# A change to a kernel

A Trainium2 kernel in raw Bass for eight cores. Each change is traced through the code before it is run; then its result is given, and at the end why.

## The inputs

From the reference program:

~~~python
kernel_name = 'mk_adaln_d1_jaxref_2048_7e5292'
~~~

The reference program's inputs, by name, type and shape, before any split over the cores:

~~~text
L0_attn_x: float32 [8, 2048, 2048]
L0_attn_Wq: float32 [2048, 2048]
L0_attn_Wk: float32 [2048, 512]
L0_attn_Wv: float32 [2048, 512]
L0_attn_Wo: float32 [2048, 2048]
L0_ffn_gate_w: float32 [2048, 6144]
L0_ffn_up_w: float32 [2048, 6144]
L0_ffn_down_w: float32 [6144, 2048]
L0_ffn_gate_scale: float32 [6144]
L0_ffn_up_scale: float32 [6144]
L0_ffn_down_scale: float32 [2048]
L0_c: float32 [8, 2048]
L0_wmod: float32 [2048, 12288]
~~~

## The kernel

This version passes the check below. Parts that the changes do not touch are left out, as marked.

~~~python
import math
from contextlib import ExitStack
import numpy as np
import concourse.bass as bass
import concourse.mybir as mybir
from concourse.bass_utils import run_bass_kernel_spmd
F32 = mybir.dt.float32
BF16 = mybir.dt.bfloat16
F8 = mybir.dt.float8e4
AF = mybir.ActivationFunctionType
ALU = mybir.AluOpType
AX = mybir.AxisListType
D = 2048
T = 2048
NK = 16
H, HK, HD = 16, 4, 128
I = 6144
NM = 48
EPS = 1e-5
QSCALE = 1.0 / math.sqrt(HD)
BIG = 1e30
SA, CA, GA_, SB, CB, GB_ = range(6)
_CACHE = {}
MODS = [(v, s) for s in range(4) for v in (SB, CB)]
MOD_STEP = [0, 1, 2, 3, 4, 5, 7, 8]
WB_SEQ = [["wv"] + [("m",) + MODS[i] for i in range(6)] + ["wq2"]
# ... lines 27 to 30 left out
    def put(tiles, first, slots):
        n = 16 * len(tiles)
        for i in range(n):
            sl = plan[first + i * slots // n]
            tile, kc = tiles[i // 16], i % 16
            if sl and sl[-1][0] == tile:
                sl[-1][2] = kc + 1
            else:
                sl.append([tile, kc, kc + 1])
# ... lines 40 to 48 left out
PLAN = attention_plan()
HEAD = ([("v", tc) for tc in range(8)]
# ... lines 51 to 53 left out
SA_BEHIND = {("k", 1, 1): 0, ("k", 1, 3): 1, ("v", 9): 2, ("v", 11): 3,
             ("k", 2, 1): 4, ("k", 2, 3): 5, ("v", 13): 6, ("v", 15): 7}
ROOTS = {("v", 1): (4,), ("v", 2): (5,), ("v", 3): (6, 7), ("k", 0, 0): (8,),
         ("k", 0, 1): (9,), ("k", 0, 2): (10,), ("k", 0, 3): (11,), ("v", 9): (12,), ("v", 10): (13,),
         ("v", 11): (14,), ("k", 2, 0): (15,)}
def dense_order():
    order = [("m", CA, s) for s in range(4)]
    for tile in HEAD:
        order.append(tile)
        if tile in SA_BEHIND:
            order.append(("sa", SA_BEHIND[tile]))
    order += [("b", 1), ("b", 0)] + [("q", 0, r) for r in range(4)]
    for sl in PLAN:
        order += [tile for tile, lo, hi in sl if hi == 16]
    order += [("wo", t) for t in range(4, 64)]
    return order
ORDER = dense_order()
IDX = {key: i for i, key in enumerate(ORDER)}
# ... lines 72 to 75 left out
STEPS = ["g1", "g5", "u1", "u5", "g6", "g2", "u6", "u2", "g7", "g3", "u7", "u3", "g4", "u4"]
NBLK = 4
PAIRS = 6
DOWNS = 8
# ... lines 80 to 97 left out
UNITS, SETS = ffn_plan()
GU_LOADS = [(0, R1), (1, RF), (2, R0), (3, R1), (4, R0), (5, R1)]
GU_LOADS += [(PAIRS * b + p, p % 2) for b in range(1, NBLK) for p in range(PAIRS)]
BLK = 2 * PAIRS + DOWNS
def first_down(b):
    return BLK * b + 2 * PAIRS
def set_units(z):
    own = [n for n, u in enumerate(UNITS) if u.get("z") == z]
    return own[0], own[-1]
def gu_landed(pair):
    slot = dict(GU_LOADS)[pair]
    own = [q for q, at in GU_LOADS if at == slot]
    return slot, 64 * (own.index(pair) + 1)
DR_AT = {(0, 1): 2, (0, 3): 3, (0, 5): 4, (0, 7): 5}
FIRST_AT = {(4, 1): 0, (4, 3): 1, (4, 5): 2, (4, 7): 3}
NEXT_AT = {(7, 1): 0, (7, 3): 1, (7, 5): 2, (7, 7): 3}
def step_done(n, name):
    return 14 * n + STEPS.index(name) + 1
LAST_DC = [0, 1, 2, 3, 8, 9, 10, 11, 4, 5, 6, 7, 12, 13, 14, 15]
GB_STEPS = [0, 10, 0, 10, 12, 10, 12, 10]
def gb_unit(i):
    n = 0
    while sum(GB_STEPS[:n + 1]) <= i:
        n += 1
    return n
GB_ROW = [gb_unit(16 * s + 15) + 1 for s in range(4)]
TD = {"T1": 2, "T2": 4, "T4": 6, "T3": 8, "t1": 11, "t2": 13, "t3": 15, "t4": 17}
def sf_count(b, d, i):
    return 28 * b + (4 * d + i if d < 4 else 16 + 3 * (d - 4) + i - 1)
TILES = ["11g", "11u", "22g", "12g", "22u", "12u", "21g", "21u"]
TILE_BANK = [0, 4, 3, 1, 7, 5, 2, 6]
TILE_TOK = [0, 2, 1, 0, 3, 2, 1, 3]
TILE_SLAB = [0, 0, 1, 1, 1, 1, 0, 0]
TILE_FREE = [("g", 1), ("u", 1), ("g", 2), ("g", 3), ("u", 2), ("u", 3), ("g", 4), ("u", 4)]
NSL = 262
def pos(b):
    return (b + 2) % 4
def key_blocks(qc):
    return min(qc + 1, 5)
def build():
    nc = bass.Bass("TRN2", target_bir_lowering=False)
    stack = ExitStack()
    def dram(name, shape, dtype, kind):
        return nc.dram_tensor(name, shape, dtype, kind=kind).ap()
# ... lines 142 to 148 left out
    gw = dram("gw", [24, 128, 4096], F32, "ExternalInput")
    uw = dram("uw", [24, 128, 4096], F32, "ExternalInput")
    dw = dram("dw", [2 * NBLK, 2, 128, 6, 1024], F32, "ExternalInput")
    c_p = dram("c_p", [128, 16], F32, "ExternalInput")
    gu_p = dram("gu_p", [128, 96], F32, "ExternalInput")
    ds_p = dram("ds_p", [1, D], F32, "ExternalInput")
    ident = dram("ident", [128, 128], F32, "ExternalInput")
    mask = dram("mask", [128, 2, 128], F32, "ExternalInput")
    yout = dram("y", [T, D], F32, "ExternalOutput")
    ssp = dram("ssp", [8, 128, 8, 512], BF16, "Internal")
    gbs = dram("gbs", [128, D], F32, "Internal")
    BASE, LIMIT = 16640, 229344
    def sb(name, shape, dtype, off):
        size = int(np.prod(shape[1:])) * mybir.dt.size(dtype)
        assert off % 32 == 0 and off + size <= LIMIT, (name, off, size)
        return nc.alloc_sbuf_tensor_at(name, shape, dtype, offset=off)
    O_S = BASE
    id_bf = sb("id_bf", [128, 128], BF16, O_S)
    s_mask = sb("s_mask", [128, 2, 128], BF16, O_S + 256)
# ... lines 168 to 185 left out
    O_C = O_S + 4608
# ... lines 187 to 189 left out
    O_H = O_C + 4096
# ... lines 191 to 197 left out
    O_A = O_H + 65536
    at = sb("at", [128, 4, 16, 512], BF16, O_A)
    O_K = O_A + 65536
# ... lines 201 to 205 left out
    O_B = O_K + 16384
# ... lines 207 to 209 left out
    O_Q = O_B + 32768
# ... lines 211 to 217 left out
    P_SB = O_A
    P_TL, P_TH = O_B + 24576, O_K
    h2b = [sb("h2b%d" % i, [128, 16, 512], BF16, off) for i, off in
           enumerate((O_B, O_Q, O_A + 32768, O_H + 49152))]
    s2_at = [sb("s2%d" % i, [128, 8, 512], BF16, off) for i, off in enumerate((P_S2, P_SB))]
    s3_at = [sb("s3%d" % i, [128, 8, 512], BF16, off) for i, off in enumerate((P_S3, P_SB + 8192))]
    s4_at = [sb("s4%d" % i, [128, 8, 512], BF16, off) for i, off in enumerate((P_S4, P_SB + 16384))]
# ... lines 225 to 242 left out
    yt = [(yt_lo, yt_hi)[i // 4][:, i % 4, :] for i in range(8)]
# ... lines 244 to 255 left out
    PSf = nc.alloc_psum_tensor("PSf", [128, 4096], F32)
    def bank(i, w=512):
        return PSf[:, 512 * i:512 * i + w]
    def sem(name):
        return stack.enter_context(nc.semaphore(name))
# ... lines 261 to 270 left out
    d_gs = sem("d_gs")
    d_gb = [sem("d_gb%d" % i) for i in range(4)]
    d_xr = [sem("d_xr%d" % i) for i in range(3)]
    d_x1 = [sem("d_x1%d" % i) for i in range(3)]
    d_gu = [sem("d_gu%d" % i) for i in range(3)]
    d_dr = [[sem("d_dr%d%d" % (i, k)) for k in range(2)] for i in range(2)]
    d_ds = sem("d_ds")
    d_sp = sem("d_sp")
    d_sr = [sem("d_sr%d" % i) for i in range(8)]
    d_y = [sem("d_y%d" % i) for i in range(8)]
    c_sil = sem("c_sil")
    dv = sem("dv")
    c_bf = sem("c_bf")
    ln_var = sem("ln_var")
    ln_sd = sem("ln_sd")
    ln_rs = sem("ln_rs")
    ln_xh = sem("ln_xh")
    ln_mm = sem("ln_mm")
    ln_ea = sem("ln_ea")
# ... lines 290 to 311 left out
    sa_ok = sem("sa_ok")
    tw_ok = sem("tw_ok")
    wp_mm = sem("wp_mm")
    wx_a = sem("wx_a")
    wx_d = sem("wx_d")
    fg = sem("fg")
    fu = sem("fu")
# ... lines 319 to 322 left out
    def slab(w, i):
        return w[i, :, :, :]
    def mod_slab(v, s):
        return wmod[4 * v + s - 4, :, :, :]
    def done(*tile):
        return IDX[tile] + 1
    def freed(e, *tile):
        t = IDX[tile]
        e.wait_ge(dt_fr[t % 2], t // 2 + 1)
    def landed(*what):
        key = what[0] if len(what) == 1 else what
        for slot in range(2):
            if key in WB_SEQ[slot]:
                return slot, 16 * (WB_SEQ[slot].index(key) + 1)
    def x1_landed(e):
        e.wait_ge(d_x1[0], 96)
        e.wait_ge(d_x1[1], 80)
        e.wait_ge(d_x1[2], 80)
    def sync_program(e):
        e.dma_start(cvec[:, :], c_p).then_inc(d_c, 16)
        e.dma_start(gsus[:, :], gu_p).then_inc(d_c, 16)
        for n in range(16):
            if n == 4:
                e.wait_ge(d_wb[0], 16)
            if n >= 4:
                e.wait_ge(ln_xh, n - 3)
            e.dma_start(xs[n % 4][:, :],
                        xin[n * 128:(n + 1) * 128, :]).then_inc(d_x[n % 4], 16)
        def load_x(tc):
            e.dma_start(x1c[tc % 3][:, :], xin[tc * 128:(tc + 1) * 128, :]
                        ).then_inc(d_xr[tc % 3], 16)
# ... lines 354 to 357 left out
        load_x(2)
        for tc in range(16):
            if 1 <= tc and tc + 2 < 16:
                e.wait_ge(d_x1[(tc - 1) % 3], 16 * ((tc - 1) // 3 + 1))
                e.wait_ge(ln_xh, 16 + tc)
                load_x(tc + 2)
            e.wait_ge(wo_x1, 4 * tc + 4)
            e.dma_start(yout[tc * 128:(tc + 1) * 128, :],
                        x1c[tc % 3][:, :]).then_inc(d_x1[tc % 3], 16)
        spills = [(sa_ok, 2, s2_at[0][:, :, :]), (sa_ok, 3, s3_at[0][:, :, :]),
                  (sa_ok, 4, s4_at[0][:, :, :]), (sa_ok, 7, s2_at[1][:, :, :]),
                  (sa_ok, 8, s3_at[1][:, :, :]), (sa_ok, 9, s4_at[1][:, :, :]),
                  (l2_ev, 48, h2b[2][:, 8:16, :]), (l2_ev, 64, h2b[3][:, 8:16, :])]
        def load_ds(s):
            e.dma_start(ds_b[:, :], ds_p[:, s * 512:(s + 1) * 512]
                        .partition_broadcast(128)).then_inc(d_ds, 16)
        def spill(i):
            ready, count, src = spills[i]
            e.wait_ge(ready, count)
            e.dma_start(ssp[i, :, :, :], src).then_inc(d_sp, 16)
        def refill(i):
            e.dma_start(spills[i][2], ssp[i, :, :, :]).then_inc(d_sr[i], 16)
        def load_gb(s):
            e.dma_start(gb[s][:, :], gbs[:, s * 512:(s + 1) * 512]).then_inc(d_gb[s], 16)
        e.wait_ge(dt_mm, done("wo", 63))
        load_ds(0)
        e.wait_ge(wp_mm, 14 * 2)
        for i in (0, 1, 2, 6, 7, 3, 4, 5):
            spill(i)
# ... lines 387 to 393 left out
        for b in range(NBLK):
            n0 = first_down(b)
            e.wait_ge(wp_mm, 14 * (n0 - 2))
            load_gb(0)
            e.wait_ge(wp_mm, step_done(n0 - 2, "u6"))
            load_gb(1)
            e.wait_ge(wp_mm, step_done(n0 - 1, "u3"))
            load_gb(2)
            e.wait_ge(wp_mm, step_done(n0 - 1, "u4"))
            load_gb(3)
            if b + 1 == NBLK:
                continue
            e.wait_ge(fu, 4 * (n0 + 4))
            refill(0)
            e.wait_ge(wp_mm, step_done(n0 + 7, "u6"))
            refill(1)
            e.wait_ge(wp_mm, step_done(n0 + 7, "u7"))
            refill(2)
            e.wait_ge(wp_mm, step_done(n0 + 7, "u3"))
            for i in (3, 4, 5):
                refill(i)
            for i in range(8):
                e.wait_ge(d_y[i], 128 * (b + 1))
                if i % 4 == 3:
                    refill(6 + i // 4)
        x1_landed(e)
        for i in range(8):
            e.wait_ge(d_y[i], 128 * NBLK)
    def gpsimd_program(e):
        e.dma_start(id_bf[:, :], ident).then_inc(d_k, 16)
        e.dma_start(s_mask[:, :, :], mask).then_inc(d_m, 16)
        def load_ca(s):
            e.dma_start(wa[s][:, :, :], mod_slab(CA, s)
                        ).then_inc(d_wa[s], 16)
        def load_sa(i):
            if i < 2:
                e.wait_ge(dt_mm, done("m", CA, 0))
            else:
                e.wait_ge(dt_mm, done("sa", i - 2))
            e.dma_start(sah[:, i % 2, :, :], slab(wsa, i)
                        ).then_inc(d_sah[i % 2], 16)
        def load_wb(slot, part):
            e.dma_start(wb[:, slot, :, :], part).then_inc(d_wb[slot], 16)
        def load_mod(v, s):
            load_wb(landed("m", v, s)[0], mod_slab(v, s))
# ... lines 439 to 443 left out
        for i in range(8):
            load_sa(i)
        e.wait_ge(ln_xh, 16)
        for i in range(2):
            e.dma_start(wq0[i][:, :, :], wq[0, :, 8 * i:8 * i + 8, :]
# ... lines 449 to 454 left out
        for g in range(1, 4):
            e.tensor_scalar(k_fm[g][:, :], k_fm[g][:, :], bias[:, 1, g:g + 1], None,
                            ALU.add).then_inc(kb_p, 1)
        for i in range(1, 3):
            e.wait_ge(dt_mm, done("m", *MODS[i - 1]))
# ... lines 460 to 473 left out
        for s in range(4):
# ... lines 475 to 478 left out
            e.dma_start(wos[:, s, :, :], slab(wo, s)).then_inc(d_wo[s], 16)
        def gu_piece(pair, j):
            slot = gu_landed(pair)[0]
            i, k = j // 2, j % 2
            w = (gw, uw)[i][pair, :, :].rearrange("p (c n) -> p c n", c=16)
            e.dma_start(gu8[slot][:, i, 8 * k:8 * k + 8, :],
                        w[:, 8 * k:8 * k + 8, :]).then_inc(d_gu[slot], 16)
        def load_gu(pair):
            for j in range(4):
                gu_piece(pair, j)
        def dr_piece(b, sp, j):
            k, c = j // 3, j % 3 * 2
            e.dma_start(dr[sp][k][:, c:c + 2, :], dw[2 * b + sp, k, :, c:c + 2, :]
                        ).then_inc(d_dr[sp][k], 16)
        def load_ws(j):
            if j >= 2:
                e.wait_ge(gb_st, 4 * (j - 1))
            s, k = j // 4, j % 4
            e.dma_start(ws[:, j % 2, :, :],
                        mod_slab(GB_, s)[:, 4 * k:4 * k + 4, :]).then_inc(d_ws[j % 2], 16)
        def add_tiles(b, d):
            n = first_down(b) + d
            for i in range(8):
                group, count = TILE_FREE[i]
                e.wait_ge(fg if group == "g" else fu, 4 * n + count)
                tok = 512 * (d % 4) + 128 * TILE_TOK[i]
                s = 2 * (d // 4) + TILE_SLAB[i]
                e.dma_start(yout[tok:tok + 128, s * 512:(s + 1) * 512], yt[i],
                            accum_op=ALU.add).then_inc(d_y[i], 16)
                if (d, i) in DR_AT:
                    dr_piece(b, 1, DR_AT[d, i])
                if (d, i) in FIRST_AT and b + 1 < NBLK:
                    gu_piece(PAIRS * (b + 1), FIRST_AT[d, i])
                if (d, i) in NEXT_AT and b + 1 < NBLK:
                    if NEXT_AT[d, i] == 0:
                        e.wait_ge(wp_mm, step_done(n, "u1"))
                    gu_piece(PAIRS * (b + 1) + 1, NEXT_AT[d, i])
        e.wait_ge(l2_mm, 48)
        load_gu(0)
        e.wait_ge(dt_mm, done("wo", 63))
        load_gu(1)
        load_ws(0)
        load_ws(1)
        e.wait_ge(ln_xh, 32)
        e.wait_ge(d_x1[0], 96)
        load_gu(2)
        loads = {4: [3], 6: [4], 8: [5]}
        ws_at = {}
        for j in range(2, 16):
            ws_at.setdefault(gb_unit(4 * j - 5), []).append(j)
        for n in range(1, 9):
            if n in loads:
                e.wait_ge(wp_mm, 14 * n)
                for q in loads[n]:
                    load_gu(q)
            for j in ws_at.get(n, ()):
                load_ws(j)
        e.wait_ge(d_sp, 128)
        x1_landed(e)
        for b in range(NBLK):
            n0 = first_down(b)
            if b > 0:
                for p in range(2, PAIRS):
                    e.wait_ge(wp_mm, 14 * (BLK * b + 2 * p - 2))
                    load_gu(PAIRS * b + p)
            e.wait_ge(wp_mm, 14 * (n0 - 2))
            for j in range(3):
                dr_piece(b, 0, j)
            e.wait_ge(wp_mm, step_done(n0 - 2, "u6"))
            for j in range(3, 6):
                dr_piece(b, 0, j)
            e.wait_ge(wp_mm, step_done(n0 - 1, "u3"))
            dr_piece(b, 1, 0)
            dr_piece(b, 1, 1)
            for i in range(8):
                if b > 0:
                    e.wait_ge(d_y[i], 128 * b)
            for d in range(DOWNS):
                add_tiles(b, d)
    def tensor_program(e):
        def four(dst, chunks, dc):
            for c in range(4):
                mm = e.transpose(dst.bitcast(BF16)[:, c * 128:(c + 1) * 128],
                                 chunks[c][:, dc * 128:(dc + 1) * 128], id_bf[:, :])
            return mm
        def ln1_tile(L):
            b, dc = LN1[L]
            if dc == 0:
                e.wait_ge(ln_xh, 4 * (b + 1))
            if L >= 4:
                e.wait_ge(ln_ea if L % 2 == 0 else ln_ed, L // 2 - 1)
            k = b % 2 * 4
            four(bank(L % 4), xh1[k:k + 4], dc).then_inc(ln_mm, 1)
        def ln2_tile(i, base):
            b, dc = i // 16, i % 16
            out = bank(base)
            if i >= 48:
                dc = LAST_DC[i - 48]
                out = out[:, i % 2 * 256:i % 2 * 256 + 256]
            if dc == 0:
                e.wait_ge(ln_xh, 20 + 4 * b)
            if 4 <= i < 48:
                e.wait_ge(l2_ev, i - 3)
            four(out, [xh2[b][:, c, :] for c in range(4)], dc
                 ).then_inc(l2_mm, 1)
        def columns(out, w, vec, n, lo=0, hi=16):
            for i in range(lo * n, hi * n):
                j, kc = i // 16, i % 16
                mm = e.matmul(out[:, j:j + 1], w[:, kc, j * 128:(j + 1) * 128],
                              vec[:, kc:kc + 1], start=(kc == 0), stop=(kc == 15))
            return mm
        def dense(tile, lo=0, hi=16):
# ... lines 591 to 607 left out
            elif tile[0] == "m":
                slot, count = landed(*tile)
                if lo == 0:
                    e.wait_ge(d_wb[slot], count)
                mm = columns(out, wb[:, slot], csilb, 4, lo, hi)
            elif tile[0] == "sa":
# ... lines 614 to 638 left out
            elif tile[0] == "q":
                j, r = tile[1:]
                g, tt = j // 4, j % 4
                if lo == 0 and r == 0:
# ... lines 643 to 646 left out
                    elif tt == 0:
                        slot, count = landed("wq%d" % g)
                        e.wait_ge(d_wb[slot], count)
                for kc in range(lo, hi):
                    w = wq0[kc // 8][:, kc % 8, :] if g == 0 else wb[:, g % 2, kc, :]
# ... lines 652 to 757 left out
        def fresh(b):
            e.matmul(bank(b), id_bf[:, :], h2b[0][:, 0, :], start=True, stop=True,
                     skip_group_check=True)
        def product(b, w, act, begin, end):
            last = len(w) - 1
            for kc in range(last + 1):
                mm = e.matmul(bank(b), w[kc], act[kc], start=(begin and kc == 0),
                              stop=(end and kc == last), skip_group_check=True)
            mm.then_inc(wp_mm, 1)
        def free_g(n, count):
            if n > 0:
                e.wait_ge(fg, 4 * (n - 1) + count)
        def free_u(n, count):
            if n > 0:
                e.wait_ge(fu, 4 * (n - 1) + count)
        def last_norm(n, visit):
            i = 48 + 8 * n + 2 * visit
            ln2_tile(i, visit % 2 * 4)
            ln2_tile(i + 1, visit % 2 * 4)
        def gate_up(n, z, b, p, t, first, last):
# ... lines 778 to 784 left out
            def raw(i, k, half):
                return [gu8[slot][:, i, 8 * k + c, 128 * half:128 * (half + 1)]
                        for c in range(8)]
            def summed(i):
                return [tw[i][:, c, :] for c in range(8)]
            def spare_ready(i):
                if p > 0:
                    return
                if b > 0:
                    e.wait_ge(d_sr[3 * t + i], 16 * b)
                else:
                    e.wait_ge(sa_ok, 2 + i if t == 0 else 7 + i)
            def refilled(i):
                if b > 0 and p == 0 and t == 1:
                    e.wait_ge(d_sr[6 + i], 16 * b)
            e.wait_ge(d_gu[slot], gu_landed(pair_)[1])
            if n == 0:
                e.wait_ge(l2_ev, 48)
                fresh(1)
                fresh(2)
            free_g(n, 1)
# ... lines 806 to 808 left out
            if b == 0 and p <= 1:
                e.wait_ge(sa_ok, 1 if t == 0 else 6)
            e.wait_ge(tw_ok, 8 * z + 1)
            free_g(n, 2)
# ... lines 813 to 828 left out
            if n == 2:
                e.wait_ge(sa_ok, 7)
            e.wait_ge(tw_ok, 8 * z + 3)
            e.wait_ge(wx_a, 6 * n + 1)
# ... lines 833 to 840 left out
            if n == 2:
                e.wait_ge(sa_ok, 8)
            e.wait_ge(tw_ok, 8 * z + 5)
            e.wait_ge(wx_a, 6 * n + 5)
            product(2, summed(4), s3, False, False)
            if n < 2:
                e.wait_ge(fg, 4 * n + 1)
                last_norm(n, 0)
            spare_ready(2)
            if n == 2:
                e.wait_ge(sa_ok, 9)
            e.wait_ge(wx_d, 4 * n + 1)
            product(1, raw(0, 1, 1), s4, False, True)
# ... lines 854 to 856 left out
            if n < 2:
                e.wait_ge(fu, 4 * n + 1)
                last_norm(n, 1)
            if n in GB_ROW:
                s = GB_ROW.index(n)
                e.wait_ge(one_ok, 1)
                e.wait_ge(gb_st, 16 * (s + 1))
                e.wait_ge(fg, 4 * n + 2)
                e.matmul(bank(3), ones[:, :], gacc[:, s % 2, :], start=True, stop=True,
                         skip_group_check=True).then_inc(gb_mm, 1)
# ... lines 867 to 881 left out
        def down(n, b, d, sp, u):
            def rows(k, tile):
                tok = 512 * u + 128 * tile
                return [fuse[:, 6 * k + c, tok:tok + 128] for c in range(6)]
            def part(k, half):
                return [dr[sp][k][:, c, 512 * half:512 * (half + 1)] for c in range(6)]
            def sums(k, group):
                return [sf[d % 2][k][:, c, group, :] for c in range(6)]
            whole = lambda a: [a[:, c, :] for c in range(6)]
# ... lines 891 to 897 left out
            def td_ready(i):
                e.wait_ge(td_ok, 17 * b + TD[names[i]])
            def sf_ready(i):
                e.wait_ge(sf_ok, sf_count(b, d, i))
            n0 = first_down(b)
            e.wait_ge(fu, 4 * (n0 - 1) if u < 2 else 4 * n0)
            e.wait_ge(d_dr[sp][0], 48 * (b + 1))
            free_g(n, 1)
# ... lines 906 to 942 left out
    def vector_program(e):
        own = [0]
        def mark(ins):
            own[0] += 1
            ins.then_inc(dv, 1)
        def settle():
            e.wait_ge(dv, own[0])
        def spread(n):
            settle()
            mark(e.bn_aggr(mv[:, n, :], bn[:, n % 2, :]))
            settle()
            e.tensor_scalar(vare[:, n:n + 1], mv[:, n, 1:2], EPS, None,
                            ALU.add).then_inc(ln_var, 1)
        def stats(n, tile):
            for i in range(4):
                mark(e.bn_stats(bn[:, n % 2, 6 * i:6 * i + 6],
                                tile[:, 512 * i:512 * (i + 1)]))
            spread(n)
        def inverse(n):
            e.wait_ge(ln_sd, n + 1)
            mark(e.reciprocal(rstd[:, n:n + 1], sd[:, n:n + 1]))
            settle()
        def ln1_chunk(n):
            e.wait_ge(d_x[n % 4], 16 * (n // 4 + 1))
            stats(n, xs[n % 4])
        def ln1_normal(n):
            inverse(n)
            if n in (8, 12):
                e.wait_ge(ln_mm, 16 if n == 8 else 32)
            e.tensor_scalar(xh1[n % 8][:, :], xs[n % 4][:, :], mv[:, n, 0:1],
                            rstd[:, n:n + 1], ALU.subtract,
                            ALU.mult).then_inc(ln_xh, 1)
        def ln1_evict(L):
            b, dc = LN1[L]
            e.wait_ge(ln_mm, L + 1)
            e.tensor_scalar(h[:, b, dc, :], bank(L % 4).bitcast(BF16)[:, 0:512],
                            modc[:, 1, dc:dc + 1], None, ALU.mult
                            ).then_inc(ln_ed, 1)
        def column_evict(tile, dst, plus=0.0):
            t = IDX[tile]
            e.wait_ge(dt_mm, t + 1)
            e.tensor_scalar(dst, bank(6 + t % 2, dst.shape[1]), plus, None,
                            ALU.add).then_inc(dt_fr[t % 2], 1)
        def mod_columns(v, s):
            dst = gac[:, 0, :] if v == GA_ else modc[:, {CA: 1, SB: 2, CB: 3}[v], :]
            column_evict(("m", v, s), dst[:, 4 * s:4 * s + 4],
                         1.0 if v in (CA, CB) else 0.0)
# ... lines 990 to 993 left out
        def ln1_block(b):
            ln1_chunk(4 * b)
            for n in range(4 * b, 4 * b + 4):
                if n % 4 < 3:
                    ln1_chunk(n + 1)
                ln1_normal(n)
# ... lines 1000 to 1033 left out
        def shift(b, dc):
            e.tensor_scalar(h[:, b, dc, :], h[:, b, dc, :], modc[:, 0, dc:dc + 1],
                            None, ALU.add).then_inc(hs_d, 1)
        for b in range(3):
            for dc in range(16):
                shift(b, dc)
        def q_evict(j, r):
            t = IDX["q", j, r]
            e.wait_ge(dt_mm, t + 1)
            e.tensor_scalar(q_fm[:, j % 2, r, :], bank(6 + t % 2), -QSCALE, None,
                            ALU.mult).then_inc(dt_fr[t % 2], 1)
        def gate_row(dst, src, sg):
            settle()
            mark(e.tensor_scalar(sg, src, 0.0, 2.0, ALU.is_ge, ALU.mult))
            settle()
            return e.scalar_tensor_tensor(dst, sg, 1.0, src, ALU.subtract, ALU.mult)
        def ga_gate():
            x, sg, a = (gac[:, i, :] for i in range(3))
            for s in range(4):
                freed(e, "m", GA_, s)
            mark(gate_row(a, x, sg))
            settle()
            mark(e.tensor_scalar(a, a, 0.25, None, ALU.max))
            settle()
            mark(e.scalar_tensor_tensor(a, sg, 1.0, a, ALU.subtract, ALU.mult))
            settle()
        def ga_diagonals(q):
            if q >= 2:
                e.wait_ge(dt_mm, done("row", q - 2))
            for kc in range(4):
                ins = e.tensor_scalar(gdi[:, q % 2, kc, :], id_bf[:, :],
                                      gac[:, 2, 4 * q + kc:4 * q + kc + 1], None,
                                      ALU.mult)
            ins.then_inc(ga_di, 1)
        def ga_evict(q):
            t = IDX["row", q]
            e.wait_ge(dt_mm, t + 1)
            e.tensor_scalar(ga_b[:, q * 512:(q + 1) * 512], bank(6 + t % 2), 0.0, None,
                            ALU.add).then_inc(dt_fr[t % 2], 1)
        def wo_evict(w):
            tc, s = w // 4, w % 4
# ... lines 1075 to 1083 left out
            if s == 0:
                e.wait_ge(d_xr[tc % 3], 16 * (tc // 3 + 1))
            e.tensor_tensor(x1, wot[:, w % 2, :], x1, ALU.add).then_inc(wo_x1, 1)
            e.wait_ge(wo_x1, w + 1)
            mark(e.bn_stats(bn[:, tc % 2, 6 * s:6 * s + 6], x1))
            if s == 3:
                spread(16 + tc)
        def ln2_scale(n):
            inverse(n)
            e.tensor_scalar(nmr[:, n:n + 1], mv[:, n, 0:1], rstd[:, n:n + 1], -1.0,
                            ALU.mult, ALU.mult).then_inc(ln_rs, 1)
# ... lines 1095 to 1098 left out
        e.tensor_scalar(k_fm[0][:, :], k_fm[0][:, :], bias[:, 1, 0:1], None,
                        ALU.add).then_inc(kb_d, 1)
        for r in range(4):
            q_evict(0, r)
        for m in range(NSL):
# ... lines 1104 to 1125 left out
            if m >= 7 and (m - 7) % 4 == 0 and m - 7 < 256:
# ... lines 1127 to 1129 left out
                e.tensor_scalar(
                    at[:, pos(qc // 4), 4 * g:4 * g + 4,
                       qc % 4 * 128:(qc % 4 + 1) * 128],
                    bank(5).rearrange("p (a b) -> p a b", a=4),
                    bias[:, 0, g:g + 1], None, ALU.add).then_inc(at_ae, 1)
            for tile, lo, hi in PLAN[m]:
                if hi < 16:
# ... lines 1137 to 1147 left out
        def halves(t, a=0, c=8):
            lo, hi = h2b[2 * t], h2b[2 * t + 1]
            return (lo[:, a:c, :], lo[:, 8 + a:8 + c, :], hi[:, a:c, :],
                    hi[:, 8 + a:8 + c, :])
        def s_one(t, a=0, c=8):
            a11, a12, a21, a22 = halves(t, a, c)
            e.tensor_tensor(a21, a21, a22, ALU.add).then_inc(sa_ok, 1)
        def s_two(t):
            e.wait_ge(sa_ok, 1 if t == 0 else 6)
            a11, a12, s1, a22 = halves(t)
            e.tensor_tensor(s2_at[t][:, :, :], s1, a11, ALU.subtract).then_inc(sa_ok, 1)
        def s_three(t):
            e.wait_ge(sa_ok, 2 if t == 0 else 7)
            a11, a12, s1, a22 = halves(t)
            e.tensor_tensor(s3_at[t][:, :, :], a22, s2_at[t][:, :, :], ALU.subtract
                            ).then_inc(sa_ok, 1)
        def s_four(t):
            a11, a12, s1, a22 = halves(t)
            e.tensor_tensor(s4_at[t][:, :, :], a12, s2_at[t][:, :, :], ALU.subtract
                            ).then_inc(sa_ok, 1)
        def weight_sum(z, i):
            pair_, slot = SETS[z]
            g = 8 * z + i
            r = gu8[slot]
            k = i % 2
            b11, b12 = r[:, k, 0:8, 0:128], r[:, k, 0:8, 128:256]
            b21, b22 = r[:, k, 8:16, 0:128], r[:, k, 8:16, 128:256]
            t = tw[i][:, :, :]
            if i < 2:
                e.wait_ge(d_gu[slot], gu_landed(pair_)[1])
            if i in (2, 3, 6, 7):
                e.wait_ge(tw_ok, g - 1 if i < 4 else g - 3)
            n = set_units(z)[0]
            if n > 0:
                step = ("g5", "u5", "g6", "u6", "g7", "u7", "g4", "u4")[i]
                if "d" in UNITS[n - 1]:
                    step = ("u4", "u4", "u4", "u5", "u4", "u4", "u4", "u4")[i]
                    if i < 3:
                        n -= 4
                    if i == 7:
                        e.wait_ge(fu, 4 * n)
                e.wait_ge(wp_mm, step_done(n - 1, step))
            if i < 2:
                ins = e.tensor_tensor(t, b12, b11, ALU.subtract)
            elif i < 4:
                ins = e.tensor_tensor(t, b22, tw[i - 2][:, :, :], ALU.subtract)
            elif i < 6:
                ins = e.tensor_tensor(t, b22, b12, ALU.subtract)
            else:
                ins = e.tensor_tensor(t, b21, tw[i - 4][:, :, :], ALU.subtract)
            ins.then_inc(tw_ok, 1)
        def plus_p5(n, i):
            e.wait_ge(wx_a, 6 * n + 5 + i)
            e.tensor_tensor(bank(1 + 4 * i), bank(1 + 4 * i), p5s[:, i, :],
                            ALU.add).then_inc(wx_d, 1)
        def corner(n, i):
            e.wait_ge(wp_mm, step_done(n, ("g7", "u7")[i]))
            e.tensor_tensor(bank(3 + 4 * i), bank(2 + 4 * i), p5s[:, i, :],
                            ALU.add).then_inc(wx_d, 1)
        def fuse_tile(n, k):
            unit = UNITS[n]
# ... lines 1209 to 1211 left out
            col = 1024 * unit["t"] + 512 * tt
            e.wait_ge(fg, 4 * n + k + 1)
            if step is None:
                e.wait_ge(wx_d, 4 * n + 4)
            else:
                e.wait_ge(wp_mm, step_done(n, step))
            e.scalar_tensor_tensor(
                fuse[:, m % 12, col:col + 512], bank(bk), gsus[:, 48 + m:49 + m],
                sy[:, k, :], ALU.mult, ALU.mult).then_inc(fu, 1)
        def down_sum(b, name, j):
            n0 = first_down(b)
# ... lines 1223 to 1229 left out
            free = {"T1": (n0 - 2, "u7"), "T2": (n0 - 2, "u3"), "T3": (n0 - 1, "u4"),
                    "T4": (n0 - 1, "u6"), "t1": (n0 - 1, "u6"), "t2": (n0 + 3, "u5"),
                    "t3": (n0 + 3, "u6"), "t4": (n0 + 3, "u7")}
            e.wait_ge(wp_mm, step_done(*free[name]))
            if name in ("T1", "t1"):
                e.wait_ge(d_dr[sp][0], 48 * (b + 1))
# ... lines 1236 to 1264 left out
        def down_rows(b, d, i):
# ... lines 1266 to 1271 left out
            two, three, four_ = (sf[d % 2][k][:, :, :, :] for k in range(3))
            e.wait_ge(fu, 4 * (n0 - 1) if u < 2 else 4 * n0)
            if i >= 2:
                if d >= 2:
                    e.wait_ge(wp_mm, step_done(n0 + d - 2, ("u6", "u7", "u3")[i - 2]))
                else:
                    e.wait_ge(wp_mm, step_done(n0 - 1, ("u6", "u6", "u7")[i - 2] if d == 0
                                               else "u3"))
            if i == 1:
# ... lines 1281 to 1289 left out
        def down_tile(b, d, i):
# ... lines 1291 to 1293 left out
                e.wait_ge(wx_d, 4 * n + (3 if i == 2 else 4))
            else:
                step = TILES[i][2] + {"11": "2", "12": "3", "21": "4"}[TILES[i][:2]]
                e.wait_ge(wp_mm, step_done(n, step))
            if d == 0:
                e.wait_ge(fg, 4 * n)
                e.wait_ge(d_sp, 128)
            if d % 4 == 0:
                e.wait_ge(d_gb[s], 16 * (b + 1))
            if 8 * b + d > 0:
                e.wait_ge(d_y[i], 16 * (8 * b + d))
            e.tensor_tensor(yt[i], bank(TILE_BANK[i]), gb[s][:, :], ALU.mult
                            ).then_inc(fg if TILES[i][2] == "g" else fu, 1)
        def gb_steps(n, slot):
            if n >= len(GB_STEPS):
                return
            first = sum(GB_STEPS[:n])
            for i in range(first + GB_STEPS[n] * slot // 4,
                           first + GB_STEPS[n] * (slot + 1) // 4):
# ... lines 1313 to 1344 left out
        for w in range(4, 64):
# ... lines 1346 to 1355 left out
            if w == 60:
                e.wait_ge(ln_xh, 30)
                e.wait_ge(d_x1[1], 80)
            if 60 <= w < 63:
                weight_sum(0, w - 60)
        ln2_scale(31)
        def gate_up(n, z, b, p, t, first, last):
            nz = z + 1 if last and not (p == PAIRS - 1) else None
            prep = p == PAIRS - 1 and t == 1
            def next_sum(i):
                if nz is not None:
                    weight_sum(nz, i)
            if n == 0:
                weight_sum(0, 3)
                weight_sum(0, 4)
                e.wait_ge(ln_xh, 31)
                e.wait_ge(d_x1[2], 80)
                s_three(0)
                weight_sum(0, 5)
                e.wait_ge(ln_xh, 32)
                e.wait_ge(d_x1[0], 96)
                s_four(0)
                weight_sum(0, 6)
            elif first and p == 0 and b > 0:
                for i in (4, 5, 6):
                    weight_sum(z, i)
            if n == 2:
                e.wait_ge(l2_ev, 64)
                s_one(1, 4, 8)
                e.wait_ge(l2_mm, 64)
                s_two(1)
                s_three(1)
                s_four(1)
            if first:
                weight_sum(z, 7)
            if prep:
                down_sum(b, "T1", 0)
                down_sum(b, "T1", 1)
            if n == 8:
                e.wait_ge(gb_st, 64)
            if n == 10:
                e.wait_ge(d_gs, 64)
            early = not (p == 0 and (n == 0 or (b > 0 and t == 1)))
            def early_sum(i):
                if early:
                    next_sum(i)
            def late_sum(i):
                if not early:
                    next_sum(i)
            early_sum(0)
            gb_steps(n, 0)
            early_sum(1)
# ... lines 1408 to 1449 left out
        def down(n, b, d, sp, u):
            rows = list(range(1 if d < 3 else 2, 5)) if d < 7 else []
            def next_rows(count):
                for i in range(min(count, len(rows))):
                    down_rows(b, d + 1, rows.pop(0))
# ... lines 1455 to 1502 left out
    def scalar_program(e):
        def root(n):
            e.wait_ge(ln_var, n + 1)
            e.sqrt(sd[:, n:n + 1], vare[:, n:n + 1]).then_inc(ln_sd, 1)
        def ln1_evict(L):
            b, dc = LN1[L]
            e.wait_ge(ln_mm, L + 1)
            e.activation(h[:, b, dc, :], bank(L % 4).bitcast(BF16)[:, 0:512],
                         AF.Identity, bias=0.0,
                         scale=modc[:, 1, dc:dc + 1]).then_inc(ln_ea, 1)
        def ln2_normal(n):
            e.wait_ge(ln_rs, n - 15)
            e.activation(xh2[n // 4 - 4][:, n % 4, :], x1c[(n - 16) % 3][:, :],
                         AF.Identity, bias=nmr[:, n:n + 1],
                         scale=rstd[:, n:n + 1]).then_inc(ln_xh, 1)
        def ln2_evict(i, base):
            b, dc = i // 16, i % 16
            e.wait_ge(l2_mm, i + 1 if i < 48 else i + 2 - i % 2)
            src = bank(base).bitcast(BF16)[:, 0:512]
            if i >= 48:
                dc = LAST_DC[i - 48]
                src = bank(base).bitcast(BF16)[:, i % 2 * 512:i % 2 * 512 + 512]
            e.activation(h2b[b][:, dc, :], src,
                         AF.Identity, bias=modc[:, 2, dc:dc + 1],
                         scale=modc[:, 3, dc:dc + 1]).then_inc(l2_ev, 1)
        def v_evict(tc):
            t = IDX["v", tc]
            e.wait_ge(dt_mm, t + 1)
            for i in range(2):
                ins = e.copy(v_two[i][:, :, tc * 128:(tc + 1) * 128],
                             bank(6 + t % 2)[:, i * 256:(i + 1) * 256]
                             .rearrange("p (a b) -> p a b", a=2))
            ins.then_inc(dt_fr[t % 2], 1)
        def k_evict(tt, kh):
            t = IDX["k", tt, kh]
            e.wait_ge(dt_mm, t + 1)
            e.copy(k_fm[kh][:, tt * 512:(tt + 1) * 512],
                   bank(6 + t % 2)).then_inc(dt_fr[t % 2], 1)
# ... lines 1541 to 1593 left out
        def spare(n, i):
            e.wait_ge(wp_mm, step_done(n, ("g1", "u1")[i]))
            if n > 0:
                e.wait_ge((fg, fu)[i], 4 * (n - 1) + 3)
            e.copy(bank(1 + 4 * i), bank(4 * i)).then_inc(wx_a, 1)
        def keep_p5(n, i):
            e.wait_ge(wp_mm, step_done(n, ("g5", "u5")[i]))
            if n == 0:
                e.wait_ge(wo_x1, 64)
            else:
                e.wait_ge(wx_d, 4 * (n - 1) + 3 + i)
            e.copy(p5s[:, i, :], bank(3 + 4 * i)).then_inc(wx_a, 1)
        def spare_six(n, i):
            e.wait_ge(wp_mm, step_done(n, ("g6", "u6")[i]))
            if n > 0:
                e.wait_ge((fg, fu)[i], 4 * n)
            e.copy(bank(2 + 4 * i), bank(1 + 4 * i)).then_inc(wx_a, 1)
# ... lines 1611 to 1623 left out
        def last_evict(n, visit):
            if n < 2:
                i = 48 + 8 * n + 2 * visit
                ln2_evict(i, visit % 2 * 4)
                ln2_evict(i + 1, visit % 2 * 4)
# ... lines 1629 to 1656 left out
def _host_consts():
    i = np.arange(128)[:, None]
    j = np.arange(128)[None, :]
    mask = np.zeros((128, 2, 128), np.float32)
    mask[:, 0, :] = np.where(j > i, 0.0, BIG)
    mask[:, 1, :] = np.where(j <= i, 0.0, BIG)
    return mask, np.eye(128, dtype=np.float32)
# ... lines 1664 to 1670 left out
    def slabs(a, n=512):
        a = np.asarray(a, np.float32)
        return f32(a.reshape(a.shape[0] // 128, 128, a.shape[1] // n, n)
                   .transpose(2, 1, 0, 3))
# ... lines 1675 to 1706 left out
~~~

## The check

Each version is built for the chip and then run in the instruction-level simulator with its race detector on. The run must end, and the outputs must be finite and agree with the reference within bounds. A version can fail by a data race, a semaphore race, a deadlock, NaN or inf, wrong values, a read of memory that it has not written, or a refusal by the build. The simulator fills memory that was never written with NaN and refuses most reads of bytes that still belong to an earlier tile. The race detector takes semaphore waits and drains, with what follows from them, as order. Queue order serves between TensorE's matmuls and transposes, except in the row-tile case below; on another engine it does not order a compute instruction's write after an earlier compute instruction's read, whatever the distance. It also counts as data races, when nothing orders them, two engines on one PSUM bank and 32-partition quadrant, reads included; two matmuls from different row tiles of one tiling mode into one bank and quadrant; and two Pool instructions in which different Q7 cores both read or both write the same 16 partitions, the cores being counted from each operand's start partition. A wait on an engine's compute instruction covers its earlier compute instructions. Most reads of SBUF or PSUM bytes last written under another tensor's name are refused, padding included.

## Change 1, to the kernel above

~~~diff
--- before.py
+++ after.py
@@ -108,9 +108,6 @@
     slot = dict(GU_LOADS)[pair]
     own = [q for q, at in GU_LOADS if at == slot]
     return slot, 64 * (own.index(pair) + 1)
-DR_AT = {(0, 1): 2, (0, 3): 3, (0, 5): 4, (0, 7): 5}
-FIRST_AT = {(4, 1): 0, (4, 3): 1, (4, 5): 2, (4, 7): 3}
-NEXT_AT = {(7, 1): 0, (7, 3): 1, (7, 5): 2, (7, 7): 3}
 def step_done(n, name):
     return 14 * n + STEPS.index(name) + 1
 LAST_DC = [0, 1, 2, 3, 8, 9, 10, 11, 4, 5, 6, 7, 12, 13, 14, 15]
@@ -122,6 +119,8 @@
     return n
 GB_ROW = [gb_unit(16 * s + 15) + 1 for s in range(4)]
 TD = {"T1": 2, "T2": 4, "T4": 6, "T3": 8, "t1": 11, "t2": 13, "t3": 15, "t4": 17}
+def tile_place(d, i):
+    return 512 * (d % 4) + 128 * TILE_TOK[i], 512 * (2 * (d // 4) + TILE_SLAB[i])
 def sf_count(b, d, i):
     return 28 * b + (4 * d + i if d < 4 else 16 + 3 * (d - 4) + i - 1)
 TILES = ["11g", "11u", "22g", "12g", "22u", "12u", "21g", "21u"]
@@ -155,6 +154,7 @@
     ident = dram("ident", [128, 128], F32, "ExternalInput")
     mask = dram("mask", [128, 2, 128], F32, "ExternalInput")
     yout = dram("y", [T, D], F32, "ExternalOutput")
+    ysc = dram("ysc", [T, D], F32, "Internal")
     ssp = dram("ssp", [8, 128, 8, 512], BF16, "Internal")
     gbs = dram("gbs", [128, D], F32, "Internal")
     BASE, LIMIT = 16640, 229344
@@ -277,6 +277,7 @@
     d_ds = sem("d_ds")
     d_sp = sem("d_sp")
     d_sr = [sem("d_sr%d" % i) for i in range(8)]
+    d_ya = sem("d_ya")
     d_y = [sem("d_y%d" % i) for i in range(8)]
     c_sil = sem("c_sil")
     dv = sem("dv")
@@ -364,8 +365,8 @@
             e.wait_ge(wo_x1, 4 * tc + 4)
             e.dma_start(yout[tc * 128:(tc + 1) * 128, :],
                         x1c[tc % 3][:, :]).then_inc(d_x1[tc % 3], 16)
-        spills = [(sa_ok, 2, s2_at[0][:, :, :]), (sa_ok, 3, s3_at[0][:, :, :]),
-                  (sa_ok, 4, s4_at[0][:, :, :]), (sa_ok, 7, s2_at[1][:, :, :]),
+        spills = [(sa_ok, 2, s2_at[0][:, :, :]), (sa_ok, 4, s3_at[0][:, :, :]),
+                  (sa_ok, 3, s4_at[0][:, :, :]), (sa_ok, 7, s2_at[1][:, :, :]),
                   (sa_ok, 8, s3_at[1][:, :, :]), (sa_ok, 9, s4_at[1][:, :, :]),
                   (l2_ev, 48, h2b[2][:, 8:16, :]), (l2_ev, 64, h2b[3][:, 8:16, :])]
         def load_ds(s):
@@ -403,15 +404,26 @@
             load_gb(3)
             if b + 1 == NBLK:
                 continue
-            e.wait_ge(fu, 4 * (n0 + 4))
-            refill(0)
-            e.wait_ge(wp_mm, step_done(n0 + 7, "u6"))
-            refill(1)
-            e.wait_ge(wp_mm, step_done(n0 + 7, "u7"))
-            refill(2)
-            e.wait_ge(wp_mm, step_done(n0 + 7, "u3"))
-            for i in (3, 4, 5):
-                refill(i)
+            if b > 0:
+                e.wait_ge(d_ya, 256 * b)
+            for d in range(DOWNS):
+                n = n0 + d
+                for i in range(8):
+                    group, count = TILE_FREE[i]
+                    e.wait_ge(fg if group == "g" else fu, 4 * n + count)
+                    tok, col = tile_place(d, i)
+                    e.dma_start(ysc[tok:tok + 128, col:col + 512], yt[i]).then_inc(d_y[i], 16)
+                    if d == 7 and i == 1:
+                        e.wait_ge(wp_mm, step_done(n, "u6"))
+                        refill(1)
+                    if d == 7 and i == 3:
+                        e.wait_ge(wp_mm, step_done(n, "u7"))
+                        refill(2)
+                        e.wait_ge(wp_mm, step_done(n, "u3"))
+                        for k in (3, 4, 5):
+                            refill(k)
+                if d == 3:
+                    refill(0)
             for i in range(8):
                 e.wait_ge(d_y[i], 128 * (b + 1))
                 if i % 4 == 3:
@@ -496,23 +508,17 @@
             s, k = j // 4, j % 4
             e.dma_start(ws[:, j % 2, :, :],
                         mod_slab(GB_, s)[:, 4 * k:4 * k + 4, :]).then_inc(d_ws[j % 2], 16)
+        def add_block(b, c):
+            e.dma_start(yout[128 * c:128 * (c + 1), :], ysc[128 * c:128 * (c + 1), :],
+                        accum_op=ALU.add).then_inc(d_ya, 16)
         def add_tiles(b, d):
             n = first_down(b) + d
             for i in range(8):
                 group, count = TILE_FREE[i]
                 e.wait_ge(fg if group == "g" else fu, 4 * n + count)
-                tok = 512 * (d % 4) + 128 * TILE_TOK[i]
-                s = 2 * (d // 4) + TILE_SLAB[i]
-                e.dma_start(yout[tok:tok + 128, s * 512:(s + 1) * 512], yt[i],
+                tok, col = tile_place(d, i)
+                e.dma_start(yout[tok:tok + 128, col:col + 512], yt[i],
                             accum_op=ALU.add).then_inc(d_y[i], 16)
-                if (d, i) in DR_AT:
-                    dr_piece(b, 1, DR_AT[d, i])
-                if (d, i) in FIRST_AT and b + 1 < NBLK:
-                    gu_piece(PAIRS * (b + 1), FIRST_AT[d, i])
-                if (d, i) in NEXT_AT and b + 1 < NBLK:
-                    if NEXT_AT[d, i] == 0:
-                        e.wait_ge(wp_mm, step_done(n, "u1"))
-                    gu_piece(PAIRS * (b + 1) + 1, NEXT_AT[d, i])
         e.wait_ge(l2_mm, 48)
         load_gu(0)
         e.wait_ge(dt_mm, done("wo", 63))
@@ -527,11 +533,17 @@
         for j in range(2, 16):
             ws_at.setdefault(gb_unit(4 * j - 5), []).append(j)
         for n in range(1, 9):
+            own = ws_at.get(n, [])
             if n in loads:
                 e.wait_ge(wp_mm, 14 * n)
-                for q in loads[n]:
-                    load_gu(q)
-            for j in ws_at.get(n, ()):
+                gu_piece(loads[n][0], 0)
+                gu_piece(loads[n][0], 1)
+                for j in own[:1]:
+                    load_ws(j)
+                own = own[1:]
+                gu_piece(loads[n][0], 2)
+                gu_piece(loads[n][0], 3)
+            for j in own:
                 load_ws(j)
         e.wait_ge(d_sp, 128)
         x1_landed(e)
@@ -541,6 +553,13 @@
                 for p in range(2, PAIRS):
                     e.wait_ge(wp_mm, 14 * (BLK * b + 2 * p - 2))
                     load_gu(PAIRS * b + p)
+                    if p == 2:
+                        for i in range(8):
+                            e.wait_ge(d_y[i], 128 * b)
+                        if b > 1:
+                            e.wait_ge(d_ya, 256 * (b - 1))
+                    for c in range(4):
+                        add_block(b - 1, 4 * (p - 2) + c)
             e.wait_ge(wp_mm, 14 * (n0 - 2))
             for j in range(3):
                 dr_piece(b, 0, j)
@@ -548,13 +567,17 @@
             for j in range(3, 6):
                 dr_piece(b, 0, j)
             e.wait_ge(wp_mm, step_done(n0 - 1, "u3"))
-            dr_piece(b, 1, 0)
-            dr_piece(b, 1, 1)
-            for i in range(8):
-                if b > 0:
-                    e.wait_ge(d_y[i], 128 * b)
-            for d in range(DOWNS):
-                add_tiles(b, d)
+            for j in range(6):
+                dr_piece(b, 1, j)
+            if b + 1 < NBLK:
+                e.wait_ge(fu, 4 * (n0 + 4))
+                load_gu(PAIRS * (b + 1))
+                e.wait_ge(wp_mm, step_done(n0 + 7, "u1"))
+                load_gu(PAIRS * (b + 1) + 1)
+            else:
+                e.wait_ge(d_ya, 256 * b)
+                for d in range(DOWNS):
+                    add_tiles(b, d)
     def tensor_program(e):
         def four(dst, chunks, dc):
             for c in range(4):
@@ -793,7 +816,7 @@
                 if b > 0:
                     e.wait_ge(d_sr[3 * t + i], 16 * b)
                 else:
-                    e.wait_ge(sa_ok, 2 + i if t == 0 else 7 + i)
+                    e.wait_ge(sa_ok, (2, 4, 4)[i] if t == 0 else 7 + i)
             def refilled(i):
                 if b > 0 and p == 0 and t == 1:
                     e.wait_ge(d_sr[6 + i], 16 * b)
@@ -1162,6 +1185,7 @@
             e.tensor_tensor(s3_at[t][:, :, :], a22, s2_at[t][:, :, :], ALU.subtract
                             ).then_inc(sa_ok, 1)
         def s_four(t):
+            e.wait_ge(sa_ok, 2 if t == 0 else 7)
             a11, a12, s1, a22 = halves(t)
             e.tensor_tensor(s4_at[t][:, :, :], a12, s2_at[t][:, :, :], ALU.subtract
                             ).then_inc(sa_ok, 1)
@@ -1368,13 +1392,11 @@
             if n == 0:
                 weight_sum(0, 3)
                 weight_sum(0, 4)
+                s_four(0)
+                weight_sum(0, 5)
                 e.wait_ge(ln_xh, 31)
                 e.wait_ge(d_x1[2], 80)
                 s_three(0)
-                weight_sum(0, 5)
-                e.wait_ge(ln_xh, 32)
-                e.wait_ge(d_x1[0], 96)
-                s_four(0)
                 weight_sum(0, 6)
             elif first and p == 0 and b > 0:
                 for i in (4, 5, 6):
@@ -1395,7 +1417,7 @@
                 e.wait_ge(gb_st, 64)
             if n == 10:
                 e.wait_ge(d_gs, 64)
-            early = not (p == 0 and (n == 0 or (b > 0 and t == 1)))
+            early = n != 0
             def early_sum(i):
                 if early:
                     next_sum(i)
~~~

### Trace

1. Hunks in order.
 - DR_AT, FIRST_AT and NEXT_AT go. `tile_place` gives row and column offsets.
 - New DRAM tensor `ysc` [2048, 2048] F32 and semaphore `d_ya`.
 - Spills: s3 of t=0 now needs sa_ok 4, s4 needs 3.
 - Sync stores blocks 0 to 2 from `yt` into `ysc` (`d_y`), with the refills between them.
 - Pool gets `add_block` (ysc added into yout), splits pairs 3 and 4 around a `load_ws`, loads `dr[1]` and the next block's gate/up pairs without the tile interleave, and runs `add_tiles` only for the last block.
 - PE `spare_ready` uses (2, 4, 4).
 - Vector: `s_four` gets a wait and moves ahead of `s_three`; the ln_xh 32 / d_x1[0] 96 pair goes; `early = n != 0`.

2. Is `ysc` fully written before it is read? `TILE_TOK` with `TILE_SLAB` gives (0,0),(2,0),(1,1),(0,1),(3,1),(2,1),(1,0),(3,0): eight distinct places. d%4 selects 512 rows and d//4 selects 1024 columns, so 64 stores cover 2048 x 2048. Pool waits `d_y[i] >= 128*b` for all i before the first `add_block(b-1, 0)`; eight stores of 16 per i make 128 per block. Every byte has landed by then.

3. Counts of `d_ya`. p runs 2 to 5 and c runs 0 to 3, so blocks 0 to 15, each +16: 256 per block. At b=1 the adds of block 0 bring 256, and sync waits `256 * 1` before overwriting `ysc`. At b=2 Pool waits 256 before adding block 1 to the same yout rows, reaching 512, which sync awaits. At b=3 Pool adds block 2 (768) and waits `256 * 3` before `add_tiles`. Each count equals everything issued so far, and no later add can be issued before the wait, so no other increment can fill it. Initial yout writes are covered by `x1_landed(e)` on Pool.

4. Counts of `d_y`, which two queues now increment. Sync issues stores for b=0..2; Pool issues adds for b=3. Vector waits `d_y[i], 16*(8*b+d)` before refilling `yt[i]`, and each transfer waits for fg/fu raised after that write. One transfer per i is in flight, and the handover at 384 is ordered. Sync's last wait of 512 follows Pool's `d_ya` 768 through program order, so all adds have landed at the end.

5. Are the new DMAs legal? Accumulate must be issued from GpSimd according to the Trainium skill, and it is. The [128, 2048] blocks have 128 rows outermost and disjoint destinations, and no other access of those bytes is in flight. Sync's stores cannot cast. The `yt` dtype is left out; its eight 512-wide tiles went to an F32 `yout` before, and four F32 tiles fill exactly the 8192 bytes of each half refilled by 6 and 7. F32 fits.

6. Can sync deadlock? At d=3, i=7 it has waited fu >= 4*(n0+3)+4 = 4*(n0+4), the old condition of `refill(0)`. At d=7 it waits for u6 after tile 1 and for u7, u3 after tile 3. Vector's d=7 tiles need only the d=6 stores, issued already, so the printed waits let PE reach u3. `refill(6)` and `refill(7)` still follow `d_y >= 128*(b+1)`. Sync's `d_ya` wait needs Pool's p=2..5 adds, which need only old stores and earlier units. No cycle appears.

7. `ws` between the pieces: at n=4 own is [7, 8, 9]; `load_ws(7)` waits gb_st 24. GB_STEPS sums are 0, 10, 10, 20, 32, 42, 54, 64, so step 23 lies in unit 4, slot 1, and pair 3 is summed only later. At n=6 own is [12, 13, 14] and the wait is 44, step 43 in unit 6 slot 0. At n=8 own is empty. Pieces still number four per pair, so `d_gu` totals stay at 64.

8. Swap of s3 and s4, t=0. `s_one` and `s_two` give 1 and 2, `s_four` 3, `s_three` 4. `s_four` reads s2 behind `e.wait_ge(sa_ok, 2 ...)`. Spills wait 4 for s3 and 3 for s4; PE waits 4 for both. For t=1 the order and 7, 8, 9 remain. `weight_sum(0, 5)` needs no product, so PE waiting at sa_ok 4 cannot block it.

9. Removed waits: is s4's memory still `x1c[0]` when `s_four` writes? Chunks 13, 14, 15 occupy x1c[1], x1c[2], x1c[0]; the removed pair released x1c[0]. The placement lines for `P_S4` and `x1c` are left out. Printed evidence: Pool guards `load_gu(2)`, into slot R0, with ln_xh 32 and d_x1[0] 96, so x1c[0] appears to lie under R0. R0 is live together with s4 during gate/up, which speaks against s4 sharing it. tw[4] in the `P_TH` half was already written under the x1c[1] wait alone, so tw[5] and tw[6] beside it seem to need no more. A residual doubt remains, but no printed overlap.

10. Earlier loads. `dr[1]` pieces 2 to 5 now follow u3 of n0-1, the guard of pieces 0 and 1; previously they also stood behind fg 4*n0+1. Pair 6(b+1) follows fu 4*(n0+4), the same release as `refill(0)`: all of unit n0+3 is done, Vector's earlier reads included. Pair 6(b+1)+1 follows u1 of n0+7 for all pieces, where the old pieces also followed tiles. Whether g4 or u4 still needs the `dr[1][1]` bytes is in left-out lines; the explicit waits look written for whole buffers.

11. `early` at p=0, t=1, b>0: `weight_sum(nz, 0)` waits for pair 1's load and for g5 of this unit. The load was issued after u1 of n0+7 and depends on nothing in this unit. The refills PE needs come from sync after the stores. Other units already use this order; no cycle is visible.

12. Weighing: counts, coverage and ordering of the new DRAM path close. The riskiest new access is `s_four` writing s4 without the x1c[0] waits; the closest support is Pool's `e.wait_ge(d_x1[0], 96)` before `load_gu(2)`, which places that buffer under R0. Second is the early `dr[1]` load behind u3. If either fails, a data race would come first. The forecast is a pass.

Verdict before the run: it passes the check (chance of passing: 71 in 100).

### Result

The version was refused by the build.

~~~text
AssertionError: dma_start(accum_op=add): each DMA descriptor would accumulate 16384 source elements, over the DGE compute engine's limit of 2048 (NEURON_ISA_TPB_DMA_MAX_CCE_ELEMENT); on TRN2 such a descriptor aborts, hangs or returns wrong sums. Pass max_dma_last_dim=8192 (bytes) or smaller to split the rows.
  line 1718, in kernel: _CACHE["nc"] = build()
  line 1673, in build: block.gpsimd(gpsimd_program)
  line 562, in gpsimd_program: add_block(b - 1, 4 * (p - 2) + c)
  line 512, in add_block: e.dma_start(yout[128 * c:128 * (c + 1), :], ysc[128 * c:128 * (c + 1), :],
~~~

## Trying a fix

The build refuses `add_block(b - 1, 4 * (p - 2) + c)`: one accumulating descriptor would carry 16384 source elements, over the limit of 2048. The change's `add_block` takes 128 full rows of `yout` and `ysc`. Both sides are contiguous DRAM, 128 * 2048 = 262144 F32 elements; the reported count fits an even cut into 16 runs, 262144 / 16 = 16384, which ignores the row ends. A repair has to cap the run at 2048 elements, 8192 bytes in F32, without changing the 16 blocks or the 256 that `d_ya` gains per block. The message's own `max_dma_last_dim=8192` does that on the one DMA; splitting it by columns would change the counts. `add_tiles` accumulates 512-element row pieces from `yt` and stays below the limit.

~~~diff
--- before.py
+++ after.py
@@ -511,5 +511,5 @@
         def add_block(b, c):
             e.dma_start(yout[128 * c:128 * (c + 1), :], ysc[128 * c:128 * (c + 1), :],
-                        accum_op=ALU.add).then_inc(d_ya, 16)
+                        accum_op=ALU.add, max_dma_last_dim=8192).then_inc(d_ya, 16)
         def add_tiles(b, d):
             n = first_down(b) + d
~~~

Each run becomes 2048 F32 elements, exactly the limit and not over it, so the refusal should go. A block is still one DMA with one increment of 16, so every `d_ya` wait keeps its value, and the bytes added are the same. The refusal came before any simulation, so a race could still show: `s_four(0)` now writes before the waits on `ln_xh` 32 and `d_x1[0]` 96, and its placement is left out. That is the main risk. Chance of passing: 73 in 100.

The patched version stopped with an error in the simulator.

~~~text
RuntimeError: Attempt to update semaphore #151 d_y0 in software dma but it must start at 0 and instead its value is 384
~~~

### A second try, on top of the first

The first fault is gone: the build passes, and the simulator now stops at one that it hid. It refuses a software DMA on `d_y0`, which must start at 0 but holds 384. In the change, sync's stores into `ysc` raise each `d_y[i]` by 128 in blocks 0 to 2, 3 * 128 = 384; then Pool's `add_tiles` of block 3 makes its first update of the same semaphore. Step 4 counted that handover but missed this rule; the Trainium skill's DMA page asks for 0 at first DMA use. A repair has to give Pool's adds semaphores of their own, from 0, and move their readers: Vector's reuse waits in block 3 after d = 0, at 16 * d, and sync's last wait, at 128. At d = 0 Vector still waits for the stores.

~~~diff
--- before.py
+++ after.py
@@ -280,4 +280,5 @@
     d_ya = sem("d_ya")
     d_y = [sem("d_y%d" % i) for i in range(8)]
+    d_yl = [sem("d_yl%d" % i) for i in range(8)]
     c_sil = sem("c_sil")
     dv = sem("dv")
@@ -431,5 +432,5 @@
         x1_landed(e)
         for i in range(8):
-            e.wait_ge(d_y[i], 128 * NBLK)
+            e.wait_ge(d_yl[i], 128)
     def gpsimd_program(e):
         e.dma_start(id_bf[:, :], ident).then_inc(d_k, 16)
@@ -519,5 +520,5 @@
                 tok, col = tile_place(d, i)
                 e.dma_start(yout[tok:tok + 128, col:col + 512], yt[i],
-                            accum_op=ALU.add).then_inc(d_y[i], 16)
+                            accum_op=ALU.add).then_inc(d_yl[i], 16)
         e.wait_ge(l2_mm, 48)
         load_gu(0)
@@ -1325,5 +1326,7 @@
             if d % 4 == 0:
                 e.wait_ge(d_gb[s], 16 * (b + 1))
-            if 8 * b + d > 0:
+            if b + 1 == NBLK and d > 0:
+                e.wait_ge(d_yl[i], 16 * d)
+            elif 8 * b + d > 0:
                 e.wait_ge(d_y[i], 16 * (8 * b + d))
             e.tensor_tensor(yt[i], bank(TILE_BANK[i]), gb[s][:, :], ALU.mult
~~~

`d_yl` is raised only by Pool and starts at 0; `d_y` is raised only by sync and ends at 384, which Pool's wait of 128 * 3 and Vector's of 16 * 24 still reach. The eight adds per slot give 128 for sync's last wait. Eight more semaphores could exceed the supply, or a left-out line could still wait for `d_y` in block 3. The run reached block 3, which speaks against an earlier deadlock; a race reported later remains possible. Chance of passing: 80 in 100.

The patched version passed the check.

The passing run confirms the 2048-element cap and the separate `d_yl` semaphores together, though not on a chip. The patch cures both faults and gives up eight more semaphores, no overlap. Moving sync's stores off `d_y` instead would also separate the two uses. The first forecast says `s_four(0)` writes "before the waits on `ln_xh` 32 and `d_x1[0]` 96"; on Vector the change deletes that pair, and Pool keeps its own.

## Why change 1 failed

The rule that decides the refusal is the limit of 2048 elements per accumulating descriptor on trn2; the Trainium skill's DMA page gives the same maximum for the accumulate unit (CCE). Before the change, `add_tiles` met it by its shape: it adds pieces 512 wide into a tensor 2048 wide, whose rows cannot merge. Those lines remain for the last block.

The runs showed a second fault. A semaphore that a software DMA (one issued from Pool) updates has to stand at 0 at its first such use, and the simulator enforces this. Before the change only Pool's adds raised `d_y`, so it started at 0. The change let sync's stores raise it first and left the last block's adds on it.

On a chip. The build refuses this version, so no program exists and nothing reaches a chip.

The trace in hindsight. Step 5 went wrong. It asked "Are the new DMAs legal?" and answered with the queue, the 128 rows, disjoint destinations and overlap. It never sized a descriptor. Step 12 ranked only data races as risks, so a refusal by the build was not weighed.

The printed code gave the sign: `add_block` slices full rows of two tensors with D = 2048. A single row already stands at the limit, so any merging of rows exceeds it. The change raised the row width fourfold and made both sides contiguous.

Step 4 saw the second fault's lines, "`d_y`, which two queues now increment", and settled only that the handover at 384 is ordered. Its counts and those of step 3 recount correctly, but it did not hold the 384 against the rule that a semaphore has to stand at 0 at its first software DMA.

The doubts of steps 9 and 10, the memory of s4 and the early `dr[1]` load, brought no fault: the patched version keeps both and passed.

To carry over. When a change adds an accumulating DMA or widens one, count the elements per descriptor against the 2048 limit on trn2, and assume that contiguous rows on both sides may be merged unless `max_dma_last_dim` bounds the run. When DMAs move to another queue, check also that each semaphore of a Pool DMA is still at 0 at its first use there.
